# A change to a kernel

A Trainium2 kernel in raw Bass. Each change is traced through the code before it is run; then its result is given, and at the end why.

## The inputs

From the reference program:

~~~python
kernel_name = 'mk_conv_preact_d2_conv_nchw128_r2_985831'
~~~

The reference program's inputs, by name, type and shape:

~~~text
x: float32 [16, 64, 64, 64]
L0_conv_w_in: float32 [128, 64]
L0_conv_b_in: float32 [128]
L0_conv_kg_w1: float32 [128, 128]
L0_conv_kg_b1: float32 [128]
L0_conv_kg_w2: float32 [1152, 128]
L0_conv_kg_b2: float32 [1152]
L0_conv_w_out: float32 [64, 128]
L0_conv_b_out: float32 [64]
L1_conv_w_off: float32 [18, 64, 3, 3]
L1_conv_b_off: float32 [18]
L1_conv_w_mask: float32 [9, 64, 3, 3]
L1_conv_b_mask: float32 [9]
L1_conv_w_def: float32 [64, 64, 3, 3]
L1_conv_w_1x1: float32 [64, 91, 1, 1]
L1_conv_b_1x1: float32 [64]
L1_conv_bn_gamma: float32 [64]
L1_conv_bn_beta: float32 [64]
L1_conv_bn_mean: float32 [64]
L1_conv_bn_var: float32 [64]
~~~

## The kernel

This version passes the check below. Parts that the changes do not touch are left out, as marked.

~~~python
from contextlib import ExitStack
import concourse.bass as bass
from concourse import mybir
F32 = mybir.dt.float32
I32 = mybir.dt.int32
ALU = mybir.AluOpType
ACT = mybir.ActivationFunctionType
B, C, H, W = 16, 64, 64, 64
HID = 2 * C
PIX = H * W
KK = 9
CH = 512
NCH = PIX // CH
ROWS = CH // W
TILES = CH // 128
NT = PIX // 128
PW = W + 2
TR = H + 1
REC = 2 * C
OM = 41
MROW = 32
EPS = 1e-5
PE_TAPS = 6
CONV_STEPS = KK - PE_TAPS
KERNEL_STEPS = 7 + PE_TAPS
PAIRS = KK // 2
GROUPS = PAIRS + 1
COPIES = GROUPS + 1
# ... lines 29 to 39 stand in the diff
)
def is_first(n):
    return isinstance(n, int) and n == 0
def group(b, g, plan, sample, steps):
    done = 0
    for units, step in plan:
        if units > done:
            sample(b, g, done, units)
            done = units
        name, _, number = step.partition(" ")
        if name in steps:
            steps[name](b, g, int(number or 0))
    if done < KK:
        sample(b, g, done, KK)
# ... lines 54 to 60 stand in the diff
    x = ins["x"].rearrange("b c h w -> b c (h w)")
    y = out.rearrange("b c h w -> b c (h w)")
    with ExitStack() as ctx:
        def sb(name, shape, dt=F32):
            return ctx.enter_context(nc.sbuf_tensor(name, shape, dt))
        def ps(name):
            return ctx.enter_context(nc.psum_tensor(name, [128, CH], F32))
        def sem(name):
            return ctx.enter_context(nc.semaphore(name))
        ident = sb("ident", [128, 128])
        pair2 = sb("pair2", [128, 128])
        grid = sb("grid", [128, NT, 2 * KK])
        base = sb("base", [128, B])
# ... lines 74 to 77 left out
        w_om = sb("w_om", [128, 6, OM])
        w_1x1a = sb("w_1x1a", [C, C])
        w_last = sb("w_last", [C + OM, C])
# ... lines 81 to 87 left out
        half_bom = sb("half_bom", [OM, 1])
# ... lines 89 to 98 left out
        xb = sb("xb", [128, 2, PIX])
        xh = sb("xh", [128, PW, PW])
        n0_z = sb("n0_z", [128, 2, CH])
        n0, zs, th = n0_z, n0_z[0:C, 0, :], n0_z[0:C, 1, :]
        mr0 = sb("mr0", [128, 2])
        kb = sb("kb", [128, KK])
        diag = sb("diag", [128, PE_TAPS, 128])
        uc = sb("uc", [128, 2, CH])
        stat1 = sb("stat1", [128, NCH, 6])
        aggr1 = sb("aggr1", [128, 2])
        gmean1 = sb("gmean1", [128, 1])
        dev1 = sb("dev1", [128, 1])
        sq1 = sb("sq1", [128, 1])
# ... lines 112 to 121 stand in the diff
        fl = sb("fl", [128, NT, 2 * KK])
        w0 = sb("w0", [128, NT, 2 * KK])
        ti = sb("ti", [128, NT, 2 * KK], I32)
        cat = sb("cat", [128, 2, PIX])
        idx = sb("idx", [128, 2 * NCH, KK, TILES], I32)
        wgt = sb("wgt", [128, 2 * NCH, KK, TILES, 4])
        w_def = wgt[:, :, :, :, :].rearrange("p g k t d -> p (g k t d)")[0:C, 0:KK * C]
        ixu = sb("ixu", [128, 2, KK, TILES], I32)
        gat = sb("gat", [128, KK, TILES * 2 * REC])
        pairs = sb("pairs", [128, PAIRS, TILES, 2 * C])
        single = sb("single", [128, TILES // 2, 2 * C])
        val = sb("val", [128, 2, CH])
        oc = sb("oc", [C, CH])
        mish = [uc, gat[:, 1, :].rearrange("p (j c) -> p j c", j=2)]
        tap_ps = [ps("tap_ps0"), ps("tap_ps1")]
        z_ps = ps("z_ps")
        xh_ps = ps("xh_ps")
        yo_ps = ps("yo_ps")
        tr_ps = ps("tr_ps")
        om_ps = ps("om_ps")
        wgt_ps = ps("wgt_ps")
        conv_ps = [(tr_ps, om_ps), (z_ps, wgt_ps)]
        weights_in = sem("weights_in")
        cleared, consts_set = sem("cleared"), sem("consts_set")
        border_out = sem("border_out")
        set_chain = sem("set_chain")
        set_dve, set_pe, set_act = sem("set_dve"), sem("set_pe"), sem("set_act")
        tick_pe, tick_act, tick_dve, tick_pool = sem("tick_pe"), sem("tick_act"), sem("tick_dve"), sem("tick_pool")
        x_in = [sem("x_in_lower"), sem("x_in_upper")]
        x_stat_done, kernel_dve, kernel_pe, kernel_act = sem("x_stat_done"), sem("kernel_dve"), sem("kernel_pe"), sem("kernel_act")
        n0_done, xh_mm, xh_done = sem("n0_done"), sem("xh_mm"), sem("xh_done")
        conv, taps_mm = sem("conv"), sem("taps_mm")
        clip, mished = sem("clip"), sem("mished")
        exp_done, ln_done, tanh_done = sem("exp_done"), sem("ln_done"), sem("tanh_done")
# ... lines 156 to 164 stand in the diff
        ixu_done = sem("ixu_done")
        gathered = [sem(f"gathered{k}") for k in range(KK)]
        wgt_done = sem("wgt_done")
        scaled, summed, tap_mm, tap_done, z_mm = sem("scaled"), sem("summed"), sem("tap_mm"), sem("tap_done"), sem("z_mm")
        zs_done, th_done, mul_done, oc_done, oc_out = (sem("zs_done"), sem("th_done"), sem("mul_done"),
                                                       sem("oc_done"), sem("oc_out"))
        tick = {"pe": tick_pe, "act": tick_act, "dve": tick_dve, "pool": tick_pool}
        def held(eng, who, s, v):
            eng.wait_ge(s, v)
            eng.sem_inc(tick[who], 1)
        WEIGHTS = {
            "ident": ident[:, :], "pair2": pair2[:, :],
            "grid": grid[:, :, :], "base": base[:, :], "w_in": w_in[:, :], "w_out": w_out[:, :],
            "kg_w1": kg_w1[:, :], "kg_w2": kg_w2[:, :, :], "w_om": w_om[:, :, :], "w_def": w_def,
            "w_1x1a": w_1x1a[:, :], "w_cat": w_last[C:C + OM, :], "vec": vec[:, :], "b_1x1": b_1x1[:, :],
# ... lines 180 to 183 left out
        b_om, gamma, beta = vec[0:OM, 3:4], vec[0:C, 4:5], vec[0:C, 5:6]
        bn_mean, bn_var = vec[0:C, 6:7], vec[0:C, 7:8]
        def span(c):
            return bass.ds(c * CH, CH)
        def steps_ps(n):
            return z_ps if isinstance(n, int) and n == 1 else xh_ps
        def pairs_back(n):
            return 1 if is_first(n) else 0
        def inner(buf, lo, hi, r0, c0):
            return buf[lo:hi, bass.ds(r0, ROWS), c0:c0 + W]
# ... lines 194 to 201 stand in the diff
                if not is_first(n):
                    sp.wait_ge(x_in[h], n * 16)
# ... lines 204 to 217 stand in the diff
                sp.dma_start(dst, oc[:, :]).then_inc(oc_out, 16)
            load_x(0, 1)
            for name, tile in WEIGHTS.items():
# ... lines 221 to 229 stand in the diff
            store_last(0)
            with sp.Fori(0, NCH // 2) as s:
                store_chunks(0, s)
            def image(b, more, load):
                if load:
                    sp.wait_ge(np_done, b * 2 + 2)
                    load_x(b + 2, 1)
                with sp.Fori(0, 4) as g:
# ... lines 238 to 246 left out
                if more:
                    store_chunks(b + 1, 3)
                store_out(b, 6)
                store_out(b, NCH - 1)
                if load:
                    load_x(b + 2, 0)
            with sp.Fori(0, B - 2) as b:
                image(b, True, True)
# ... lines 255 to 272 stand in the diff
                        q = b * NCH + two * 2 + i
                        held(pool, "pool", ixu_done, q + 1)
                        for k in range(KK):
                            held(pool, "pool", summed, q * KK + (k + 1))
                            for t in range(TILES):
                                pool.indirect_dma_start(gat[:, k, t * 2 * REC:(t + 1) * 2 * REC], None, table_rows,
                                                        bass.IndirectOffsetOnAxis(ixu[:, i, k, t:t + 1], 0)).then_inc(gathered[k], 16)
            with pool.Fori(0, B) as b:
                image(b)
        @block.tensor
        def _(pe):
            pe.sem_inc(xh_mm, 2)
            pe.sem_inc(yo_mm, 2)
            pe.sem_inc(tr_mm, 2)
            pe.sem_inc(px_mm, 2)
            pe.sem_inc(tap_mm, GROUPS)
            pe.sem_inc(z_mm, 2)
            pe.wait_ge(weights_in, ALL_WEIGHTS)
            def x_mean(n):
                pe.wait_ge(kernel_dve, n * KERNEL_STEPS + 1)
                pe.matmul(steps_ps(n)[:, MEAN:MEAN + 1], pair2[C:, :], aggr0[C:, 0:1], start=True, stop=True).then_inc(kernel_pe, 1)
            def x_var(n):
                pe.wait_ge(kernel_dve, n * KERNEL_STEPS + 4)
                pe.matmul(steps_ps(n)[:, VAR:VAR + 1], pair2[C:, :], sq0[C:, :], start=True, stop=True).then_inc(kernel_pe, 1)
            def x_norm(n):
                pe.wait_ge(kernel_dve, n * KERNEL_STEPS + 6)
                pe.matmul(steps_ps(n)[:, POOL:POOL + 1], w_in[C:, :], dev0[C:, :], start=True, stop=True).then_inc(kernel_pe, 1)
            def hidden_units(n):
# ... lines 301 to 307 left out
            def hidden(n, s):
                held(pe, "pe", x1_done, n * NCH + 1)
                held(pe, "pe", rec_done, n * NCH + 1)
                held(pe, "pe", om_act, n * NCH + 2)
                held(pe, "pe", px_done, n * NCH + 1)
                for j in range(2):
# ... lines 314 to 316 left out
                    pe.matmul((xh_ps, yo_ps)[j][:, :], w_in[C:, :], n0[C:, j, :], start=True, stop=True).then_inc(xh_mm, 1)
            def taps(n, s, j, buf=0):
                held(pe, "pe", xh_done, n * NCH + (NCH + 2))
                held(pe, "pe", kernel_dve, n * KERNEL_STEPS + KERNEL_STEPS)
                if not is_first(n) or s > 1:
                    held(pe, "pe", mished, n * NCH + s * 2 + (j - 1) - 2 * pairs_back(n))
                for k in range(PE_TAPS):
                    m = pe.matmul(conv_ps[buf][j][:, :], diag[:, k, :], inner(xh, 0, 128, (s * 2 + j) * ROWS + k // 3, k % 3),
                                  start=(k == 0), stop=(k == PE_TAPS - 1))
                m.then_inc(taps_mm, 1)
            def project(n, s, buf=0):
                for j in range(2):
                    q = n * NCH + s * 2 + j
                    pe.wait_ge(mished, q + 1)
                    pe.wait_ge(x1_done, n * NCH + s * 2 + 1)
                    pe.matmul((xh_ps, yo_ps)[j][:, :], w_out[:, :], mish[buf][:, j, :], start=True, stop=True).then_inc(yo_mm, 1)
            def group_mean(n):
                pe.wait_ge(gn_dve, n * GN_STEPS + 1)
                pe.matmul(xh_ps[:, 0:1], pair2[:, :], aggr1[:, 0:1], start=True, stop=True).then_inc(gn_pe, 1)
            def group_var(n):
# ... lines 337 to 358 stand in the diff
                for t in range(2 * TILES):
                    m = pe.transpose(xh_ps[:, t * OM:(t + 1) * OM], omc[:, t // TILES, t % TILES * 128:(t % TILES + 1) * 128], ident[0:OM, 0:OM])
                m.then_inc(px_mm, 2)
            def transposes(q, p):
                pe.wait_ge(summed, q * KK + (KK + min(2 * p + 2, KK)))
                pe.wait_ge(tap_done, q * COPIES + (2 if p == 0 else p + 1))
                for t in range(TILES if p < PAIRS else TILES // 2):
                    m = pe.transpose(tap_ps[p % 2][:, t * 128:(t + 1) * 128], pairs[:, p, t, :] if p < PAIRS else single[:, t, :], ident[:, :])
                m.then_inc(tap_mm, 1)
            def product(b, g, p):
# ... lines 369 to 371 left out
                if p == PAIRS:
                    held(pe, "pe", cat_done, (b + 1) * NCH)
# ... lines 374 to 376 left out
                else:
                    pe.matmul(z_ps[0:C, :], w_last[:, :], cat[0:C + OM, b % 2, span(g)], start=False, stop=True).then_inc(z_mm, 1)
            def sample(b, g, lo=0, hi=KK):
                q = b * NCH + g
                for k in range(lo, hi):
# ... lines 382 to 386 left out
                        transposes(q, PAIRS)
                        product(b, g, PAIRS - 1)
                        product(b, g, PAIRS)
            x_mean(0)
            x_var(0)
            x_norm(0)
            hidden_units(0)
# ... lines 394 to 421 stand in the diff
                    x_var(1)
                if s == 2:
                    x_norm(1)
                    hidden_units(1)
                    kernels(1)
            def image(b, more, further):
                steps = {"taps": lambda b, g, i: taps(b + 1, g, i), "project": lambda b, g, i: project(b + 1, g),
                         "group_mean": lambda b, g, i: group_mean(b + 1), "group_var": lambda b, g, i: group_var(b + 1),
                         "last_row": lambda b, g, i: last_row(b + 1), "to_table": lambda b, g, i: to_table(b + 1, i),
                         "offsets": lambda b, g, i: offsets(b + 1, i, i % 2), "to_pixels": lambda b, g, i: to_pixels(b + 1, i)} if more else {}
                if further:
                    steps["hidden"] = lambda b, g, i: hidden(b + 2, i)
                    steps["x_mean"] = lambda b, g, i: x_mean(b + 2)
                    steps["x_var"] = lambda b, g, i: x_var(b + 2)
                    steps["x_norm"] = lambda b, g, i: x_norm(b + 2)
                    steps["hidden_units"] = lambda b, g, i: hidden_units(b + 2)
# ... lines 438 to 447 left out
            with pe.Fori(0, B - 2) as b:
                image(b, True, True)
            image(B - 2, True, False)
            image(B - 1, False, False)
        @block.scalar
        def _(act):
            act.sem_inc(xh_done, 2)
            act.sem_inc(px_done, 1)
            act.sem_inc(tap_done, 2)
            act.sem_inc(zs_done, 1)
            act.sem_inc(rec_done, 1)
            act.sem_inc(om_act, 2)
# ... lines 460 to 462 left out
            def x_var(n):
                act.wait_ge(kernel_pe, n * 5 + 2)
                act.activation(std0[:, :], steps_ps(n)[:, VAR:VAR + 1], ACT.Sqrt, bias=eps_c[:, :]).then_inc(kernel_act, 1)
            def x_norm(n):
                act.wait_ge(kernel_pe, n * 5 + 3)
                act.activation(pooled[:, :], steps_ps(n)[:, POOL:POOL + 1], ACT.Identity, bias=b_in).then_inc(kernel_act, 1)
            def hidden_units(n):
                act.wait_ge(kernel_pe, n * 5 + 4)
                act.activation(hcx[:, :], steps_ps(n)[:, UNITS:UNITS + 1], ACT.Relu, bias=kg_b1).then_inc(kernel_act, 1)
            def hidden(n, s):
                held(act, "act", conv, n * (NCH * CONV_STEPS) + 1)
                for j in range(2):
                    held(act, "act", xh_mm, n * NCH + s * 2 + (j + 3))
                    act.activation(inner(xh, 0, 128, (s * 2 + j) * ROWS + 1, 1), (xh_ps, yo_ps)[j][:, :].rearrange("p (r w) -> p r w", r=ROWS),
# ... lines 477 to 486 left out
                    act.activation(u[:, j, :], u[:, j, :], ACT.Ln, bias=one_c[:, :]).then_inc(ln_done, 1)
            def tanh(n, s, buf=0):
                u = mish[buf]
                for j in range(2):
                    act.wait_ge(ln_done, n * NCH + s * 2 + (j + 1))
                    act.activation(u[:, j, :], u[:, j, :], ACT.Tanh).then_inc(tanh_done, 1)
            def group_var(n):
# ... lines 494 to 511 stand in the diff
                bank = (om_ps, yo_ps)[j]
                act.wait_ge(om_mm, q + 1)
                act.wait_ge(px_mm, q + 1)
                if not is_first(n) or c > 1:
                    act.wait_ge(cat_done, q - j)
                act.activation(omc[0:MROW, j, :], bank[0:MROW, :], ACT.Identity, bias=b_om[0:MROW, :])
                act.activation(omc[MROW:OM, j, :], bank[MROW:OM, :], ACT.Tanh, bias=half_bom[MROW:OM, :], scale=0.5).then_inc(om_act, 1)
                act.wait_ge(om_act, q + 3)
# ... lines 520 to 530 stand in the diff
                    held(act, "act", math, (b + indices) * MATH_STEPS)
                    held(act, "act", gathered[KK - 1], q * (16 * TILES))
                    act.activation(ixu[:, bass.ds((q + 1) % 2, 1), :, :].rearrange("p o k t -> p (o k t)"),
                                   idx[:, bass.ds((q + 1) % (2 * NCH), 1), :, :].rearrange("p o k t -> p (o k t)"), ACT.Copy).then_inc(ixu_done, 1)
                for k in range(lo, hi):
                    if k % 2 == 0 and k > 0:
                        p = k // 2 - 1
                        act.wait_ge(tap_mm, q * GROUPS + (GROUPS + p + 1))
                        act.wait_ge(z_mm, q * GROUPS + (p + 1))
                        act.activation(val[:, p % 2, :], tap_ps[p % 2][:, :], ACT.Copy).then_inc(tap_done, 1)
                    if k == KK - 1:
                        act.wait_ge(tap_mm, q * GROUPS + 2 * GROUPS)
                        for h in range(2):
                            act.activation(cat[0:C, b % 2, span(g)].rearrange("p (t h x) -> p t h x", h=2, x=128)[:, :, h, :],
                                           tap_ps[PAIRS % 2][C * h:C * h + C, 0:CH // 2].rearrange("p (t x) -> p t x", x=128), ACT.Copy).then_inc(tap_done, 1)
                if hi < KK:
                    return
                act.wait_ge(z_mm, q * GROUPS + (GROUPS + 2))
# ... lines 549 to 552 left out
            def sample_last(b, g, lo, hi):
                sample(b, g, lo, hi, 2)
            def sample_end(b, g, lo, hi):
                sample(b, g, lo, hi, 0)
            x_var(0)
            x_norm(0)
            hidden_units(0)
            act.wait_ge(cleared, 2)
            for s in range(NCH // 2):
                hidden(0, s)
            for s in range(NCH // 2):
                exp(0, s, s % 2)
                ln(0, s, s % 2)
                tanh(0, s, s % 2)
# ... lines 567 to 586 stand in the diff
                    x_norm(1)
                    hidden_units(1)
# ... lines 589 to 595 stand in the diff
                    steps["x_var"] = lambda b, g, i: x_var(b + 2)
                    steps["x_norm"] = lambda b, g, i: x_norm(b + 2)
                    steps["hidden_units"] = lambda b, g, i: hidden_units(b + 2)
                group(b, 0, PLAN_FIRST, sample, steps)
                with act.Fori(1, 4) as g:
                    group(b, g, PLAN_BLOCK0, sample, steps)
                group(b, 4, PLAN_NORM, sample, steps)
                for i in range(3):
# ... lines 604 to 606 left out
            with act.Fori(0, B - 2) as b:
                image(b, True, True)
            image(B - 2, True, False)
            image(B - 1, False, False)
        @block.vector
        def _(dve):
            dve.sem_inc(x1_done, 1)
            dve.sem_inc(oc_done, 1)
            dve.sem_inc(conv, 1)
            dve.sem_inc(n0_done, 1)
            dve.sem_inc(summed, KK)
# ... lines 618 to 626 left out
            def x_stats(n, s):
                held(dve, "dve", x_in[1], n * 16 + 16)
                for j in range(2):
                    dve.bn_stats(stat0[C:, bass.ds(s * 2 + j, 1), :].rearrange("p o s -> p (o s)"), xb[C:, n % 2, span(s * 2 + j)]).then_inc(x_stat_done, 1)
            def x_mean(n):
                held(dve, "dve", x_stat_done, n * NCH + NCH)
                dve.bn_aggr(aggr0[C:, :], stat0[C:, :, :].rearrange("p c s -> p (c s)")).then_inc(kernel_dve, 1)
            def x_var(n):
# ... lines 635 to 640 left out
            def x_norm(n):
# ... lines 642 to 646 left out
            def kernels(n):
# ... lines 648 to 651 left out
                for k in range(PE_TAPS):
                    dve.tensor_scalar(diag[:, k, :], ident[:, :], kb[:, k:k + 1], None, ALU.mult).then_inc(kernel_dve, 1)
            def convolve(n, s, row, buf=0):
                if row == PE_TAPS // 3:
                    held(dve, "dve", xh_done, n * NCH + (NCH + 2))
                q0 = n * NCH + s * 2
                for k in range(3 * row, 3 * row + 3):
                    for j in range(2):
                        acc = conv_ps[buf][j][:, :].rearrange("p (r w) -> p r w", r=ROWS)
                        src = inner(xh, 0, 128, (s * 2 + j) * ROWS + k // 3, k % 3)
                        if k == PE_TAPS:
                            dve.wait_ge(taps_mm, q0 + (j + 1))
                        else:
                            dve.wait_ge(conv, q0 * CONV_STEPS + (2 * (k - PE_TAPS) + j))
                        dve.scalar_tensor_tensor(acc, src, kb[:, k:k + 1], acc, ALU.mult, ALU.add).then_inc(conv, 1)
                if row < 2:
                    return
                for j in range(2):
                    if not is_first(n):
                        dve.wait_ge(yo_mm, q0 + (j + 1))
                    elif s > 1:
                        dve.wait_ge(yo_mm, q0 + (j - 1))
                    dve.wait_ge(conv, q0 * CONV_STEPS + (2 * CONV_STEPS + j))
                    dve.tensor_scalar(mish[buf][:, j, :], conv_ps[buf][j][:, :], 20.0, None, ALU.min).then_inc(clip, 1)
            def project(n, s, buf=0):
                for j in range(2):
                    dve.wait_ge(tanh_done, n * NCH + s * 2 + (j + 1))
                    dve.tensor_tensor(mish[buf][:, j, :], mish[buf][:, j, :], conv_ps[buf][j][:, :], ALU.mult).then_inc(mished, 1)
            def residual(n, s):
                held(dve, "dve", x_in[0], n * 16 + 16)
                for j in range(2):
                    q = n * NCH + s * 2 + j
                    own = xb[:, n % 2, span(s * 2 + j)]
                    held(dve, "dve", yo_mm, q + 3)
                    dve.scalar_tensor_tensor(own, (xh_ps, yo_ps)[j][:, :], b_out, own, ALU.add, ALU.add).then_inc(x1_done, 1)
                    held(dve, "dve", x1_done, q + 2)
                    dve.bn_stats(stat1[:, bass.ds(s * 2 + j, 1), :].rearrange("p o s -> p (o s)"), own).then_inc(st_done, 1)
            def group_mean(n):
                held(dve, "dve", st_done, n * NCH + NCH)
                dve.bn_aggr(aggr1[:, :], stat1[:, :, :].rearrange("p c s -> p (c s)")).then_inc(gn_dve, 1)
            def group_var(n):
                dve.wait_ge(gn_pe, n * 2 + 1)
                dve.tensor_copy(gmean1[:, :], xh_ps[:, 0:1]).then_inc(gn_dve, 1)
                dve.tensor_tensor(dev1[:, :], aggr1[:, 0:1], xh_ps[:, 0:1], ALU.subtract).then_inc(gn_dve, 1)
                dve.wait_ge(gn_dve, n * GN_STEPS + 3)
                dve.scalar_tensor_tensor(sq1[:, :], dev1[:, :], dev1[:, :], aggr1[:, 1:2], ALU.mult, ALU.add).then_inc(gn_dve, 1)
            def normalise(n, half):
                if half == 0:
                    dve.wait_ge(gn_act, n + 1)
                    dve.reciprocal(rstd1[:, :], std1[:, :]).then_inc(gn_dve, 1)
                    held(dve, "dve", gn_dve, n * GN_STEPS + 5)
                lo, r0 = half * C, 1 - half
                dve.tensor_scalar(np1[lo:lo + C, r0:r0 + H, 1:1 + W],
                                  xb[lo:lo + C, n % 2, :].rearrange("p (r w) -> p r w", r=H),
                                  gmean1[lo:lo + C, :], rstd1[lo:lo + C, :], ALU.subtract, ALU.mult).then_inc(np_done, 1)
            def points_of(n, part, counter, before, g0, groups):
# ... lines 708 to 710 left out
                slots = bass.ds((n % 2) * NCH + g0, groups)
                tiles = bass.ds(g0 * TILES, groups * TILES)
                if part == 0:
                    held(dve, "dve", px_done, n * NCH + (g0 + groups + 1))
                    then(1, dve.tensor_tensor(pt[:, tiles, :], px[:, tiles, 0:2 * KK], grid[:, tiles, :], ALU.add))
                    then(2, dve.tensor_scalar(pt[:, tiles, :], pt[:, tiles, :], -1.0, float(H), ALU.max, ALU.min))
# ... lines 717 to 720 left out
                if part == 1:
                    then(7, dve.tensor_scalar(fl[:, tiles, :], fl[:, tiles, :], float(H - 1), None, ALU.min))
                    then(8, dve.tensor_tensor(pt[:, tiles, :], pt[:, tiles, :], fl[:, tiles, :], ALU.subtract))
                    then(9, dve.tensor_scalar(w0[:, tiles, :], pt[:, tiles, :], -1.0, 1.0, ALU.mult, ALU.add))
                    then(10, dve.scalar_tensor_tensor(fl[:, tiles, 0:KK], fl[:, tiles, 0:KK], float(PW), fl[:, tiles, KK:2 * KK], ALU.mult, ALU.add))
                    then(11, dve.tensor_scalar(idx[:, slots, :, :].rearrange("p g k t -> p g t k"),
                                               fl[:, tiles, 0:KK].rearrange("p (g t) k -> p g t k", g=groups),
                                               base[:, bass.ds(n, 1)], None, ALU.add))
                if part == 2:
                    then(12, dve.tensor_tensor(w0[:, tiles, 0:KK], w0[:, tiles, 0:KK], px[:, tiles, MROW:OM], ALU.mult))
                    then(13, dve.tensor_tensor(pt[:, tiles, 0:KK], pt[:, tiles, 0:KK], px[:, tiles, MROW:OM], ALU.mult))
# ... lines 732 to 737 left out
            def points(n, part):
                points_of(n, part, math, n * MATH_STEPS, 0, NCH)
            def first_points(s, part):
                points_of(0, part, first_math, s * MATH_STEPS, 2 * s, 2)
            def add_corners(q, k):
                p, half = k // 2, k % 2
                if half == 0:
                    held(dve, "dve", tap_mm, q * GROUPS + (p + 1))
                total = pairs[:, p, :, half * C:half * C + C] if p < PAIRS else single[:, :, :].rearrange("p t (h c) -> p (t h) c", h=2)
# ... lines 747 to 749 left out
            def sample(b, g, lo=0, hi=KK):
                q = b * NCH + g
                if lo == 0:
                    held(dve, "dve", math, b * MATH_STEPS + MATH_STEPS)
                    held(dve, "dve", scaled, q * KK)
                    dve.tensor_copy(wgt_ps[:, 0:KK * TILES * 4], wgt[:, bass.ds(q % (2 * NCH), 1), :, :, :].rearrange("p o k t d -> p (o k t d)")).then_inc(wgt_done, 1)
                    held(dve, "dve", wgt_done, q + 1)
                for k in range(lo, hi):
# ... lines 758 to 765 left out
            def finish(b, g):
# ... lines 767 to 769 left out
                dve.wait_ge(mul_done, q + 1)
                held(dve, "dve", oc_out, q * 16 + 16)
                dve.scalar_tensor_tensor(oc[:, :], th[:, :], 0.5, xb[0:C, b % 2, span(g)], ALU.mult, ALU.add).then_inc(oc_done, 1)
            for s in range(NCH // 2):
                x_stats(0, s)
            x_mean(0)
            x_var(0)
            x_norm(0)
# ... lines 778 to 796 stand in the diff
                step[0] += 1
                inst.then_inc(chain, 1)
                dve.wait_ge(chain, step[0])
            dve.wait_ge(weights_in, ALL_WEIGHTS)
            dve.wait_ge(set_pe, 1)
            then(dve.tensor_copy(w_pair[:, :, :].rearrange("p k c -> p (k c)"), tap_ps[0][:, 0:PAIRS * C]))
            then(dve.tensor_copy(w_last[0:C, :], tap_ps[0][0:C, PAIRS * C:GROUPS * C]))
            dve.sem_inc(set_dve, 1)
            dve.wait_ge(set_act, 1)
            then(dve.reciprocal(bn_scale[:, :], bn_tmp[:, :]))
            then(dve.tensor_tensor(bn_scale[:, :], bn_scale[:, :], gamma, ALU.mult))
            then(dve.tensor_tensor(bn_shift[:, :], b_1x1[:, :], bn_mean, ALU.subtract))
            then(dve.tensor_tensor(bn_shift[:, :], bn_shift[:, :], bn_scale[:, :], ALU.mult))
# ... lines 810 to 815 stand in the diff
            for part in range(3):
                first_points(0, part)
            x_var(1)
            for part in range(3):
                first_points(1, part)
            x_norm(1)
            for part in range(3):
                first_points(2, part)
# ... lines 824 to 828 left out
            dve.sem_inc(math, MATH_STEPS)
            def image(b, more, further):
                steps = {"convolve": lambda b, g, i: convolve(b + 1, g, i),
                         "project": lambda b, g, i: project(b + 1, g),
                         "residual": lambda b, g, i: residual(b + 1, g), "group_mean": lambda b, g, i: group_mean(b + 1),
                         "group_var": lambda b, g, i: group_var(b + 1), "normalise": lambda b, g, i: normalise(b + 1, i),
                         "points": lambda b, g, i: points(b + 1, i)} if more else {}
                if further:
                    steps["hidden"] = lambda b, g, i: hidden(b + 2, i)
                    steps["x_stats"] = lambda b, g, i: x_stats(b + 2, g)
                    steps["x_mean"] = lambda b, g, i: x_mean(b + 2)
                    steps["x_var"] = lambda b, g, i: x_var(b + 2)
                    steps["x_norm"] = lambda b, g, i: x_norm(b + 2)
                    steps["kernels"] = lambda b, g, i: kernels(b + 2)
                steps["finish"] = lambda b, g, i: finish(b, g - 1)
# ... lines 844 to 849 left out
                finish(b, NCH - 1)
            with dve.Fori(0, B - 2) as b:
                image(b, True, True)
            image(B - 2, True, False)
            image(B - 1, False, False)
def kernel(**inputs):
# ... lines 856 to 862 left out
    arrays["ident"] = np.eye(128, dtype=np.float32)
# ... lines 864 to 866 left out
    grid = np.zeros((128, NT, 2 * KK), np.float32)
    grid[:, :, 0:KK] = (2 * t[None, :, None] + p[:, None, None] // W - 1) + k[None, None, :] // 3
    grid[:, :, KK:] = (p[:, None, None] % W - 1) + k[None, None, :] % 3
    arrays["grid"] = grid
    arrays["base"] = np.tile((np.arange(B) % 2 * (TR * PW) + PW + 1).astype(np.float32), (128, 1))
# ... lines 872 to 877 left out
    w_om = np.zeros((2, C, 2, 3, OM), np.float32)
    for ky in range(3):
        w_om[ky % 2, :, ky // 2, :, 0:KK] = w_off[0::2, :, ky, :].transpose(1, 2, 0)
        w_om[ky % 2, :, ky // 2, :, KK:2 * KK] = w_off[1::2, :, ky, :].transpose(1, 2, 0)
        w_om[ky % 2, :, ky // 2, :, MROW:OM] = w_mask[:, :, ky, :].transpose(1, 2, 0)
    arrays["w_om"] = w_om.reshape(128, 6, OM)
    arrays["w_def"] = np.ascontiguousarray(get("L1_conv_w_def").reshape(C, C, KK).transpose(0, 2, 1)).reshape(C, KK * C)
    w_1x1 = get("L1_conv_w_1x1")[:, :, 0, 0]
    arrays["w_1x1a"] = np.ascontiguousarray(w_1x1[:, 0:C].T)
    w_cat = np.zeros((OM, C), np.float32)
    w_cat[0:KK] = w_1x1[:, C:C + 2 * KK:2].T
    w_cat[KK:2 * KK] = w_1x1[:, C + 1:C + 2 * KK:2].T
    w_cat[MROW:OM] = w_1x1[:, C + 2 * KK:].T
    arrays["w_cat"] = w_cat
    vec = np.zeros((128, 8), np.float32)
# ... lines 893 to 897 left out
    vec[MROW:OM, 3] = get("L1_conv_b_mask")
# ... lines 899 to 903 left out
    ins = {n: nc.dram_tensor("in_" + n, a.shape, mybir.dt.from_np(a.dtype), kind="ExternalInput").ap()
           for n, a in arrays.items()}
    out = nc.dram_tensor("out_0", (B, C, H, W), F32, kind="ExternalOutput").ap()
# ... lines 907 to 909 left out
~~~

## The check

Each version is built for the chip and then run in the instruction-level simulator with its race detector on. The run must end, and the outputs must be finite and agree with the reference within bounds. A version can fail by a data race, a semaphore race, a deadlock, NaN or inf, wrong values, a read of memory that it has not written, or a refusal by the build. The simulator fills memory that was never written with NaN and refuses most reads of bytes that still belong to an earlier tile.

## Change 1, to the kernel above

~~~diff
--- before.py
+++ after.py
@@ -29,11 +29,11 @@
 PLAN_FIRST = ((1, "taps 0"), (2, "taps 1"), (3, "convolve 2"), (4, "exp"), (5, "ln"), (6, "tanh"), (7, "x_stats"), (8, "project"), (KK, "residual"))
 PLAN_BLOCK0 = ((1, "finish"),) + PLAN_FIRST
 PLAN_NORM = ((1, "finish"), (1, "group_mean"), (2, "group_var"), (3, "normalise 0"), (4, "normalise 1"),
-             (4, "x_mean"), (5, "last_row"), (5, "stage 0"), (5, "x_var"), (6, "to_table 0"), (6, "x_norm"), (7, "offsets 0"), (7, "to_table 1"), (7, "hidden_units"),
+             (4, "x_mean"), (5, "last_row"), (5, "x_var"), (6, "to_table 0"), (6, "x_norm"), (7, "offsets 0"), (7, "to_table 1"), (7, "hidden_units"),
              (8, "kernels"), (8, "offsets 1"))
 PLAN_PREPARE = (
-    ((1, "to_pixels 0"), (1, "stage 1"), (2, "finish"), (2, "to_table 2"), (3, "offsets 2"), (3, "to_table 3"), (4, "offsets 3"),
-     (5, "to_pixels 1"), (5, "stage 2"), (6, "to_table 4"), (7, "offsets 4"), (7, "to_table 5"), (8, "offsets 5"), (KK, "to_pixels 2"), (KK, "stage 3")),
+    ((1, "to_pixels 0"), (2, "finish"), (2, "to_table 2"), (3, "offsets 2"), (3, "to_table 3"), (4, "offsets 3"),
+     (5, "to_pixels 1"), (6, "to_table 4"), (7, "offsets 4"), (7, "to_table 5"), (8, "offsets 5"), (KK, "to_pixels 2")),
     ((1, "to_table 6"), (2, "finish"), (2, "offsets 6"), (2, "to_table 7"), (3, "offsets 7"), (4, "to_pixels 3"),
      (6, "points 0"), (7, "points 1"), (8, "points 2")),
     ((1, "finish"), (3, "hidden 0"), (4, "hidden 1"), (5, "hidden 2"), (6, "hidden 3")),
@@ -54,7 +54,9 @@
 GN_STEPS = 5
 MEAN, VAR, POOL, UNITS, KERN = 400, 401, 402, 403, 404
 MATH_STEPS = 17
-REC_SLOT = 32 * NCH // 2
+IDX_STEP = 11
+REC_SLOT = 16 * NCH // 2
+LAST = (TR * PW - PIX) // 2
 def build(nc, ins, out):
     table = nc.dram_tensor("patch_table", (2 * TR, PW, REC), F32).ap()
     table_rows = table.rearrange("r x d -> (r x) d")
@@ -112,10 +114,9 @@
         std1 = sb("std1", [128, 1])
         rstd1 = sb("rstd1", [128, 1])
         np1 = sb("np1", [128, PW, PW])
-        stg = uc
+        np_runs = np1[:, :, :].rearrange("p r x -> p (r x)")
         rec = sb("rec", [128, 2, TILES, REC])
-        stg_l = sb("stg_l", [128, W])
-        rec_l = sb("rec_l", [W, REC])
+        rec_l = sb("rec_l", [LAST, 2 * REC])
         omc = sb("omc", [OM, 2, CH])
         px = sb("px", [128, NT, OM])
         pt = sb("pt", [128, NT, 2 * KK])
@@ -156,9 +157,9 @@
         yo_mm, x1_done, st_done = sem("yo_mm"), sem("x1_done"), sem("st_done")
         gn_dve, gn_pe, gn_act = sem("gn_dve"), sem("gn_pe"), sem("gn_act")
         np_done = sem("np_done")
-        stg_done, tr_mm, rec_done = sem("stg_done"), sem("tr_mm"), sem("rec_done")
+        tr_mm, rec_done = sem("tr_mm"), sem("rec_done")
         rec_out = [sem("rec_out0"), sem("rec_out1")]
-        last_stg, last_mm, last_rec, last_out = sem("last_stg"), sem("last_mm"), sem("last_rec"), sem("last_out")
+        last_mm, last_rec, last_out = sem("last_mm"), sem("last_rec"), sem("last_out")
         om_mm, om_act, om_done, cat_done = sem("om_mm"), sem("om_act"), sem("om_done"), sem("cat_done")
         px_mm, px_done = sem("px_mm"), sem("px_done")
         math, first_math = sem("math"), sem("first_math")
@@ -194,8 +195,8 @@
         block = ctx.enter_context(nc.Block())
         @block.sync
         def _(sp):
-            sp.sem_inc(rec_out[0], 32)
-            sp.sem_inc(rec_out[1], 32)
+            sp.sem_inc(rec_out[0], 16)
+            sp.sem_inc(rec_out[1], 16)
             sp.sem_inc(last_out, 16)
             sp.sem_inc(oc_out, 16)
             def load_x(n, h):
@@ -204,14 +205,14 @@
                 sp.dma_start(xb[C * h:C * h + C, n % 2, :], x[n, :, :] if isinstance(n, int) else x[bass.ds(n, 1), :, :].rearrange("o c p -> (o c) p")).then_inc(x_in[h], 16)
             def store_last(n):
                 sp.wait_ge(last_rec, n + 1)
-                sp.dma_start(table[bass.ds((n % 2) * TR + H, 1), 1:1 + W, :].rearrange("o x d -> (o x) d"), rec_l[:, :]).then_inc(last_out, 16)
+                dst = table_rows[bass.ds((n % 2) * (TR * PW) + PIX, 2 * LAST), :].rearrange("(t p) d -> p t d", p=LAST)
+                sp.dma_start(dst, rec_l[:, :].rearrange("p (t d) -> p t d", t=2)).then_inc(last_out, 16)
             def store_chunks(n, s):
                 for j in range(2):
                     c = s * 2 + j
                     sp.wait_ge(rec_done, n * NCH + s * 2 + (j + 2))
-                    for r in range(2):
-                        dst = table[bass.ds((n % 2) * TR + c * ROWS, ROWS), 1:1 + W, :].rearrange("(t r) x d -> r x t d", r=2)[r]
-                        sp.dma_start(dst, rec[64 * r:64 * r + 64, j, :, :]).then_inc(rec_out[j], 16)
+                    dst = table_rows[bass.ds((n % 2) * (TR * PW) + c * CH, CH), :].rearrange("(t p) d -> p t d", p=128)
+                    sp.dma_start(dst, rec[:, j, :, :]).then_inc(rec_out[j], 16)
             def store_out(b, g):
                 sp.wait_ge(oc_done, b * NCH + g + 2)
                 dst = y[b, :, span(g)] if isinstance(b, int) else y[bass.ds(b, 1), :, span(g)].rearrange("o c p -> (o c) p")
@@ -221,9 +222,9 @@
                 sp.dma_start(tile, ins[name]).then_inc(weights_in, 16)
             load_x(0, 0)
             sp.wait_ge(cleared, 2)
-            zero_runs = table_rows.rearrange("(a p n) d -> a p (n d)", a=3, p=110)
-            zeros = np1[:, :, :].rearrange("p a b -> p (a b)")[0:110, 0:zero_runs.shape[2]]
-            for a in range(3):
+            zero_runs = table_rows[TR * PW:, :].rearrange("(a p n) d -> a p (n d)", a=2, p=65)
+            zeros = np_runs[0:65, 0:zero_runs.shape[2]]
+            for a in range(2):
                 sp.dma_start(zero_runs[a], zeros).then_inc(border_out, 16)
             for h in (1, 0):
                 load_x(1, h)
@@ -255,18 +256,18 @@
             image(B - 2, True, False)
             image(B - 1, False, False)
             sp.wait_ge(oc_out, 16 * (B * NCH + 1))
-            sp.wait_ge(rec_out[0], B * REC_SLOT + 32)
-            sp.wait_ge(rec_out[1], B * REC_SLOT + 32)
+            sp.wait_ge(rec_out[0], B * REC_SLOT + 16)
+            sp.wait_ge(rec_out[1], B * REC_SLOT + 16)
             sp.wait_ge(last_out, 16 * (B + 1))
-            sp.wait_ge(border_out, 48)
+            sp.wait_ge(border_out, 32)
         @block.gpsimd
         def _(pool):
             pool.memset(xh[:, :, :], 0.0).then_inc(cleared, 1)
             pool.memset(np1[:, :, :], 0.0).then_inc(cleared, 1)
-            pool.wait_ge(border_out, 48)
+            pool.wait_ge(border_out, 32)
             def image(b):
-                held(pool, "pool", rec_out[0], b * REC_SLOT + (REC_SLOT + 32))
-                held(pool, "pool", rec_out[1], b * REC_SLOT + (REC_SLOT + 32))
+                held(pool, "pool", rec_out[0], b * REC_SLOT + (REC_SLOT + 16))
+                held(pool, "pool", rec_out[1], b * REC_SLOT + (REC_SLOT + 16))
                 held(pool, "pool", last_out, b * 16 + 32)
                 with pool.Fori(0, NCH // 2) as two:
                     for i in range(2):
@@ -337,22 +338,26 @@
                 pe.wait_ge(gn_dve, n * GN_STEPS + 4)
                 pe.matmul(xh_ps[:, 1:2], pair2[:, :], sq1[:, :], start=True, stop=True).then_inc(gn_pe, 1)
             def last_row(n):
-                held(pe, "pe", last_stg, n + 1)
-                pe.transpose(xh_ps[0:W, 128:128 + REC], stg_l[:, :], ident[:, :]).then_inc(last_mm, 1)
+                held(pe, "pe", np_done, n * 2 + 2)
+                for t in range(2):
+                    m = pe.transpose(xh_ps[0:LAST, (t + 1) * REC:(t + 2) * REC], np_runs[:, PIX + t * LAST:PIX + (t + 1) * LAST], ident[:, :])
+                m.then_inc(last_mm, 1)
                 held(pe, "pe", last_rec, n + 1)
             def to_table(n, c):
                 q = n * NCH + c
-                pe.wait_ge(stg_done, q + 1)
+                pe.wait_ge(np_done, n * 2 + 2)
                 pe.wait_ge(rec_done, q + 1)
                 for t in range(TILES):
-                    m = pe.transpose(tr_ps[:, t * 128:(t + 1) * 128], stg[:, c % 2, t * 128:(t + 1) * 128], ident[:, :])
+                    m = pe.transpose(tr_ps[:, t * 128:(t + 1) * 128], np_runs[:, c * CH + t * 128:c * CH + (t + 1) * 128], ident[:, :])
                 m.then_inc(tr_mm, 1)
-            def offsets(n, c, j):
-                held(pe, "pe", om_act, n * NCH + c + 1)
-                for i in range(6):
+            def offsets(n, c, j, lo=0, hi=6):
+                if lo == 0:
+                    held(pe, "pe", om_act, n * NCH + c + 1)
+                for i in range(lo, hi):
                     m = pe.matmul((om_ps, yo_ps)[j][0:OM, :], w_om[:, i, :], inner(np1, 0, 128, c * ROWS + 2 * (i // 3), i % 3),
                                   start=(i == 0), stop=(i == 5))
-                m.then_inc(om_mm, 1)
+                if hi == 6:
+                    m.then_inc(om_mm, 1)
             def to_pixels(n, s):
                 held(pe, "pe", om_done, n * NCH + s * 2 + 2)
                 held(pe, "pe", px_done, n * NCH + s * 2 + 1)
@@ -394,28 +399,33 @@
             kernels(0)
             for s in range(NCH // 2):
                 hidden(0, s)
-            for s in range(NCH // 2 + 2):
-                if s < NCH // 2:
-                    for j in range(2):
-                        taps(0, s, j, s % 2)
-                if s > 1:
-                    project(0, s - 2, s % 2)
-                if s == 1:
-                    for p in range(GROUPS):
-                        c0, c1 = 2 * p * C, min(2 * p + 2, KK) * C
-                        m = pe.matmul(tap_ps[0][0:c1 - c0, p * C:(p + 1) * C], w_def[:, c0:c1], w_1x1a[:, :], start=True, stop=True)
-                    m.then_inc(set_pe, 1)
+            for s in range(NCH // 2):
+                for j in range(2):
+                    taps(0, s, j, s % 2)
+                if s > 0:
+                    project(0, s - 1, (s - 1) % 2)
+            for p in range(GROUPS):
+                c0, c1 = 2 * p * C, min(2 * p + 2, KK) * C
+                m = pe.matmul(tap_ps[0][0:c1 - c0, p * C:(p + 1) * C], w_def[:, c0:c1], w_1x1a[:, :], start=True, stop=True)
+            m.then_inc(set_pe, 1)
+            project(0, NCH // 2 - 1, 1)
             group_mean(0)
             group_var(0)
             last_row(0)
             to_table(0, 0)
-            to_table(0, 1)
-            for s in range(NCH // 2):
-                for j in range(2):
-                    offsets(0, s * 2 + j, j)
-                    if s < NCH // 2 - 1:
-                        to_table(0, s * 2 + (j + 2))
-                to_pixels(0, s)
+            for c in range(2):
+                offsets(0, c, c, 0, 3)
+                to_table(0, c * 2 + 1)
+                offsets(0, c, c, 3, 6)
+                to_table(0, c * 2 + 2)
+            to_pixels(0, 0)
+            for c in range(5, NCH):
+                to_table(0, c)
+            for s in range(NCH // 2):
+                if s > 0:
+                    for j in range(2):
+                        offsets(0, s * 2 + j, j)
+                    to_pixels(0, s)
                 if s == 0:
                     x_mean(1)
                 if s == 1:
@@ -494,18 +504,12 @@
                 act.wait_ge(gn_pe, n * 2 + 2)
                 act.activation(std1[:, :], xh_ps[:, 1:2], ACT.Sqrt, bias=eps_c[:, :]).then_inc(gn_act, 1)
             def last_row(n):
-                act.wait_ge(np_done, n * 2 + 2)
-                act.activation(stg_l[:, :], np1[:, H, 1:1 + W], ACT.Copy).then_inc(last_stg, 1)
                 act.wait_ge(last_mm, n + 1)
                 act.wait_ge(last_out, n * 16 + 16)
-                act.activation(rec_l[:, :], xh_ps[0:W, 128:128 + REC], ACT.Copy).then_inc(last_rec, 1)
-            def stage(n, s):
-                for j in range(2):
-                    held(act, "act", tr_mm, n * NCH + s * 2 + (j + 1))
-                    act.activation(stg[:, j, :].rearrange("p (r w) -> p r w", r=ROWS), inner(np1, 0, 128, (s * 2 + j) * ROWS, 1), ACT.Copy).then_inc(stg_done, 1)
+                act.activation(rec_l[:, :], xh_ps[0:LAST, REC:3 * REC], ACT.Copy).then_inc(last_rec, 1)
             def to_table(n, c):
                 act.wait_ge(tr_mm, n * NCH + (c + 3))
-                act.wait_ge(rec_out[c % 2], (n * (NCH // 2) + c // 2) * 32 + 32)
+                act.wait_ge(rec_out[c % 2], (n * (NCH // 2) + c // 2) * 16 + 16)
                 act.activation(rec[:, c % 2, :, :].rearrange("p t d -> p (t d)"), tr_ps[:, :], ACT.Copy).then_inc(rec_done, 1)
             def offsets(n, c, j):
                 q = n * NCH + c
@@ -520,11 +524,11 @@
                 act.activation(omc[MROW:OM, j, :], omc[MROW:OM, j, :], ACT.Identity, bias=half_c[MROW:OM, :], scale=0.5).then_inc(om_done, 1)
             def to_pixels(n, s):
                 q0 = n * NCH + s * 2
-                held(act, "act", om_done, q0 + 2)
-                act.activation(cat[C:C + OM, n % 2, bass.ds(s * (2 * CH), 2 * CH)], omc[:, :, :].rearrange("p j c -> p (j c)"), ACT.Copy).then_inc(cat_done, 2)
                 held(act, "act", px_mm, q0 + 4)
                 act.activation(px[:, bass.ds(s * (2 * TILES), 2 * TILES), :],
                                xh_ps[:, 0:2 * TILES * OM].rearrange("p (t o) -> p t o", o=OM), ACT.Copy).then_inc(px_done, 2)
+                held(act, "act", om_done, q0 + 2)
+                act.activation(cat[C:C + OM, n % 2, bass.ds(s * (2 * CH), 2 * CH)], omc[:, :, :].rearrange("p j c -> p (j c)"), ACT.Copy).then_inc(cat_done, 2)
             def sample(b, g, lo=0, hi=KK, indices=1):
                 q = b * NCH + g
                 if indices and lo == 0:
@@ -567,20 +571,20 @@
             group_var(0)
             last_row(0)
             act.wait_ge(set_dve, 2)
-            stage(0, 0)
             to_table(0, 0)
-            to_table(0, 1)
-            for s in range(NCH // 2):
-                if s < NCH // 2 - 1:
-                    stage(0, s + 1)
+            for c in range(2):
+                to_table(0, c * 2 + 1)
+                offsets(0, c, c)
+                to_table(0, c * 2 + 2)
+            to_pixels(0, 0)
+            for c in range(5, NCH):
+                to_table(0, c)
+            act.wait_ge(first_math, IDX_STEP)
+            act.activation(ixu[:, 0, :, :], idx[:, 0, :, :], ACT.Copy).then_inc(ixu_done, 1)
+            for s in range(1, NCH // 2):
                 for j in range(2):
                     offsets(0, s * 2 + j, j)
-                    if s < NCH // 2 - 1:
-                        to_table(0, s * 2 + (j + 2))
                 to_pixels(0, s)
-                if s == 1:
-                    act.wait_ge(first_math, MATH_STEPS)
-                    act.activation(ixu[:, 0, :, :], idx[:, 0, :, :], ACT.Copy).then_inc(ixu_done, 1)
                 if s == 1:
                     x_var(1)
                 if s == 2:
@@ -589,7 +593,7 @@
             def image(b, more, further):
                 steps = {"exp": lambda b, g, i: exp(b + 1, g), "ln": lambda b, g, i: ln(b + 1, g), "tanh": lambda b, g, i: tanh(b + 1, g),
                          "group_var": lambda b, g, i: group_var(b + 1), "last_row": lambda b, g, i: last_row(b + 1),
-                         "stage": lambda b, g, i: stage(b + 1, i), "to_table": lambda b, g, i: to_table(b + 1, i),
+                         "to_table": lambda b, g, i: to_table(b + 1, i),
                          "offsets": lambda b, g, i: offsets(b + 1, i, i % 2), "to_pixels": lambda b, g, i: to_pixels(b + 1, i)} if more else {}
                 if further:
                     steps["hidden"] = lambda b, g, i: hidden(b + 2, i)
@@ -778,19 +782,13 @@
             kernels(0)
             for s in range(NCH // 2):
                 hidden(0, s)
-            for s in range(NCH // 2 + 1):
-                if s > 1:
-                    residual(0, s - 2)
-                if s < NCH // 2:
-                    convolve(0, s, 2, s % 2)
+            for s in range(NCH // 2):
                 if s > 0:
                     project(0, s - 1, (s - 1) % 2)
-            residual(0, NCH // 2 - 1)
-            dve.wait_ge(border_out, 48)
-            group_mean(0)
-            group_var(0)
-            for half in range(2):
-                normalise(0, half)
+                convolve(0, s, 2, s % 2)
+                if s > 0:
+                    residual(0, s - 1)
+            project(0, NCH // 2 - 1, 1)
             step = [0]
             chain = set_chain
             def then(inst):
@@ -810,6 +808,12 @@
             then(dve.tensor_tensor(bn_shift[:, :], bn_shift[:, :], beta, ALU.add))
             then(dve.tensor_scalar(half_bom[:, :], b_om, 0.5, None, ALU.mult))
             dve.sem_inc(set_dve, 1)
+            residual(0, NCH // 2 - 1)
+            dve.wait_ge(border_out, 32)
+            group_mean(0)
+            group_var(0)
+            for half in range(2):
+                normalise(0, half)
             for s in range(NCH // 2):
                 x_stats(1, s)
             x_mean(1)
~~~

### Trace

1. Hunks in order.
- Plans: every "stage" entry goes.
- Constants: IDX_STEP=11, REC_SLOT=64, LAST=(4290-4096)/2=97.
- Tensors: `np_runs` flattens np1 to [128,4356]; stg and stg_l go; rec_l becomes [97,256]. Semaphores stg_done and last_stg go.
- SP: rec_out starts at 16; the last-row and chunk stores are contiguous; two zero DMAs cover the second half of the table; border waits become 32.
- Pool: thresholds follow.
- PE: last_row and to_table read np_runs after np_done; offsets can be split; image 0's projects run one trip earlier; set_pe comes later; to_tables interleave.
- ACT: stage removed, to_pixels reordered, ixu copied at first_math 11.
- DVE: project, convolve, residual reordered; constant setup moved before residual(0,3).

2. Does the table hold the same records? It has 65*66=4290 rows per half. Record r*66+x is column r*66+x of np_runs: padded row r in the lower channels, row r+1 in the upper ones. Chunks c=0..7 cover 0..4095 and the last store covers 4096..4289, below 4356. Border columns are now stored from np1. `normalise` writes only columns 1..64 (rows 1..64 lower, 0..63 upper), so `pool.memset(np1...)` supplies zeros there. Values match the old zeroed border.

3. Layout. For chunk c, `"(t p) d -> p t d"` with p=128 puts table row c*512+t*128+p at rec[p,t]. The transpose of columns c*512+t*128.. puts pixel p on partition p of tr_ps block t. They agree. Last row: inputs [128,97] give outputs [97,128] at xh_ps columns 128..255 and 256..383; ACT copies `xh_ps[0:LAST, REC:3 * REC]`, those 256 columns; the store has p=97, t=2. Shapes agree and all bytes stay in one 512-column bank.

4. Is any gathered row unwritten? The largest index is 63*66+63+67=4288, and a gather spans two records, so 4289: written. For odd images add 4290, giving 8579, the last row. `table_rows[TR*PW:]` has 4290=2*65*33 rows, 33*128=4224 elements per partition from np_runs[0:65]. Image 0's gathers wait for rec_out and last_out, which cover the entire first half.

5. rec_out counts. Each j gets 4 stores of 16 per image: 64=REC_SLOT. Image 0's end is 16+64=80, which Pool awaits. ACT to_table(0,2) waits 32, meaning chunk 0's store; c=7 waits 3*16+16=64, chunk 5's store. At n=15, c=6 the wait is (60+3)*16+16=1024, where 63 stores give 1024. The end wait is 1040. Each store waits on rec_done, which follows the previous store on that semaphore, so only one is in flight. last_out likewise.

6. Waits that left with stage: PE had `stg_done` and `last_stg`, ACT had np_done and tr_mm. PE now waits `np_done, n * 2 + 2` before both readers of np1. offsets comes later on PE and is covered. The memset border bytes reach PE through cleared, SP's DMA, border_out 32, DVE normalise and np_done. Could normalise(n+1) overwrite np1 under a transpose? It follows gn_act(n+1), which follows PE group_var(n+1); the Trainium skill's tensor-engine page says MATMULs start and complete in program order, and the transposes of image n are earlier there.

7. xh_ps in last_row: ACT's Sqrt and DVE's group_var reads precede normalise, hence np_done. In the steady plan DVE x_var reads column 400 of this bank while last_row may write 128..383. The bytes are disjoint, and the old last_stg wait held no order with x_var either; the change does not create that pair. PE then holds on last_rec.

8. Image 0 ring. PE: taps0, taps1, project0, taps2, project1, taps3, project2, set matmuls, project3. DVE: convolve0; project0, convolve1, residual0; project1, convolve2, residual1; project2, convolve3, residual2; project3; setup; residual3.
- taps(0,2,j) waits mished 1 and 2, from DVE project0: met.
- PE project1 waits mished 3 and 4, x1_done 3 (initial 1 plus residual0): DVE reaches both without it.
- convolve2's clip waits yo_mm 3 and 4, from PE project0 (initial 2): met.
- residual1 waits yo_mm 5 and 6, from PE project1, which needs DVE residual0 and project1.
- Last: PE project3 waits mished 7, 8 and x1_done 7, given by DVE project3 and residual2. residual3 waits yo_mm 9 and 10. No cycle.

9. Setup moved. DVE waits set_pe, which PE raises before project3 with no wait of its own. It waits set_act, whose increment is in lines left out; no printed ACT line between its first ones and group_var(0) gives it, so nothing printed makes it depend on DVE's later work. w_def aliases wgt, and wgt is written only by first_points, after set_pe. mish[1] aliases gat; gathers start after image 0's stores.

10. PE and ACT interleave. PE: T0, O0a, T1, O0b, T2, O1a, T3, O1b, T4, P0, T5..T7. ACT: T0, T1, O0, T2, T3, O1, T4, P0, T5..T7. PE T(c) waits rec_done c+1, ACT T(c-1); ACT T(c) waits tr_mm c+3, PE T(c). ACT O0 waits om_mm 1, after T1. PE P0 waits om_done 2, then ACT P0 px_mm 4. The half-open om_ps group is crossed only by tr_ps transposes, another bank; likewise yo_ps for O1. Only i==0 starts and i==5 increments.

11. to_pixels order: px is copied first, then cat. Is omc overwritten early? ACT offsets(0,2) still waits px_mm 3 and cat_done 2. PE product waits on cat_done itself. The earlier px_done releases only xh_ps and px.

12. ixu. Step 11 writes idx slots 0..1 for first_points(0). Eleven increments of first_math mean it finished, in one engine's order. It needs px_done 3, given by ACT P0 before this wait, and x_stats(1), which needs only loads. PE x_mean(1) comes without ACT's help from behind this wait. Met.

13. SBUF: rec_l grows 512 to 1024 bytes, stg_l frees 256: +256. Printed tiles sum to about 204,500 of about 212,800 bytes; kg_w2 and others are left out, so the total cannot be formed.

14. Weighing: no fault stands. The riskiest new access is PE reading np_runs straight after normalise, closed by `pe.wait_ge(np_done, n * 2 + 2)`; next the reordered first image, closed by the counts in step 8. Unseen space margin and the set_act line are the residual doubt. The forecast is a pass.

Verdict before the run: it passes the check (chance of passing: 87 in 100).

### Result

The version failed with a data race.

~~~text
PsumBankConflict: PSUM bank conflict (core 0): PE WRITE(xh_ps) and the earlier DVE READ(xh_ps) both use PSUM bank 3, partitions 64-95, and nothing orders them: the earlier instruction is DVE instruction #368 and engine PE is only synchronized with DVE instructions through #366.
Prior Instruction I-5795 : DVE TensorTensor out=[dt.float32@dev0_set+64:[[1, 64], [1, 1]]] in=[dt.float32@aggr0_set+128:[[2, 64], [1, 1]], dt.float32@xh_ps_set+33168:[[512, 64], [1, 1]]] op=AluOpType.subtract  update:S[kernel_dve]++1
Current Instruction I-1573 :  PE Matmult out=[dt.float32@xh_ps_set+128:[[512, 97], [1, 128]]] in=[dt.float32@ident_set:[[128, 128], [1, 128]], dt.float32@np1_set+4096:[[4356, 128], [1, 97]]] start_tensor_calc=True stop_tensor_calc=True is_transpose=True tile_size=(128, 128) tile_position=(0, 0) 
~~~

## Trying a fix

Step 7 of the trace names the pair but dismisses it because the bytes are disjoint; the message counts bank 3 by partition group. The DVE read starts at 33168 = 64 * 512 + 400, the MEAN column that `x_var` subtracts, and the PE write is the first transpose of `last_row`, at column 128. In `PLAN_NORM`, PE issues `x_mean` of image b + 2, then `last_row` of b + 1. DVE reads MEAN only after `x_mean`, later than `normalise`, so the new `held(pe, "pe", np_done, n * 2 + 2)` cannot cover that read. The first PE wait that does is `kernel_dve` + 4 in `x_var`, behind `last_row`. A repair has to keep `last_row` out of the stretch from the MEAN matmul to its reads. Moving `x_mean` behind `last_row` does so without a wait that `last_row` of the last image, with no next image's `x_mean` before it, could never meet. The first image already has that order.

~~~diff
--- before.py
+++ after.py
@@ -30,5 +30,5 @@
 PLAN_BLOCK0 = ((1, "finish"),) + PLAN_FIRST
 PLAN_NORM = ((1, "finish"), (1, "group_mean"), (2, "group_var"), (3, "normalise 0"), (4, "normalise 1"),
-             (4, "x_mean"), (5, "last_row"), (5, "x_var"), (6, "to_table 0"), (6, "x_norm"), (7, "offsets 0"), (7, "to_table 1"), (7, "hidden_units"),
+             (5, "last_row"), (5, "x_mean"), (5, "x_var"), (6, "to_table 0"), (6, "x_norm"), (7, "offsets 0"), (7, "to_table 1"), (7, "hidden_units"),
              (8, "kernels"), (8, "offsets 1"))
 PLAN_PREPARE = (
~~~

PE now finishes `last_row`, including its hold on `last_rec`, before the MEAN matmul; the DVE read follows that matmul through `kernel_pe`, and PE `x_var` waits for `kernel_dve` + 4. Counts and space stay as they were. The new risk is a ring at unit 5: PE `x_mean` needs only DVE `x_mean`, which needs only `x_stats`, and ACT's `last_row` needs neither, so none forms. A second fault hidden by this one, perhaps in left-out lines, remains the main doubt. Chance of passing: 83 in 100.

The patched version passed the check.

The run confirms that `last_row` ahead of `x_mean` removes the conflict and that no ring forms; the patched version was not run on a chip. It cures the fault, and gives up only starting DVE's `bn_aggr` for the mean and the mean matmul one unit earlier. The removed `last_stg` wait did not cover the read either; the wider transposes brought the conflict. Nor does every repair have to keep `last_row` out of that stretch: another bank, or outputs that stay on partitions 0 to 63, would also separate the two accesses; neither was tried. A further wait in `last_row`, only where an `x_mean` precedes it, is untested.

## Why change 1 failed

The deciding rule is a PSUM conflict per bank and 32-partition quadrant, whatever the columns. The Trainium skill's PSUM page states it.

In the kernel before the change, the same plan order, equally without a wait, was safe because `xh_ps[0:W, 128:128 + REC]` ended at partition 63, while `x_var` reads from partition 64 up. `xh_ps[0:LAST, ...]` has 97 partitions, so it enters both upper quadrants, the last of them by partition 96 alone.

With `last_row` first, PE passes `held(pe, "pe", last_rec, n + 1)` before the mean matmul, so ACT's copy is kept apart from DVE's read as well. A chip would be harmed whenever the two accesses overlap: the skill measures TensorE write against VectorE read in one bank and quadrant as `PSUM_COLLISION`, even at disjoint columns. This kernel's chip timing is not run.

The trace in hindsight. Step 7 went wrong. It met the exact pair and closed it with "The bytes are disjoint" and "the change does not create that pair". It was right that the old `last_stg` wait gave no order with `x_var`, but it never compared the old output's partitions with the new ones. Step 3 had already noted outputs of `[97,128]`; the removed line shows `0:W`, 64 partitions, and PE's `x_mean` reads `aggr0[C:, 0:1]`, which shows that these statistics are kept on partitions 64 and up. Together these show that the pair of engines was old but the shared quadrant was new.

Step 14 then named SBUF space and `set_act` as the residual doubt, and this pair not at all. Steps 8, 10 and 12, on the first image and the copy of `ixu`, hold in the patched version, which differs only in the plan order.

To carry over. When a change widens the partition range of a PSUM output, list every other engine's access to that bank that no wait orders with it, and compare 32-partition quadrants before and after; disjoint columns do not separate them.
